# A change to a kernel

A Trainium2 kernel in raw Bass. Each change is traced through the code before it is run; then its result is given, and at the end why.

## The inputs

From the reference program:

~~~python
kernel_name = 'mk_xattn_ffn_d1_seqx_r2_d8ec2c'
~~~

The reference program's inputs, by name, type and shape:

~~~text
x: float32 [8, 100, 512]
ctx_1024: float32 [8, 722, 512]
L0_xattn_in_proj_w: float32 [1536, 512]
L0_xattn_in_proj_b: float32 [1536]
L0_xattn_out_proj_w: float32 [512, 512]
L0_xattn_out_proj_b: float32 [512]
L0_xattn_wq: float32 [512, 512]
L0_xattn_bq: float32 [512]
L0_xattn_wk: float32 [512, 512]
L0_xattn_bk: float32 [512]
L0_xattn_wv: float32 [512, 512]
L0_xattn_bv: float32 [512]
L0_xattn_w1: float32 [2048, 512]
L0_xattn_b1: float32 [2048]
L0_xattn_w2: float32 [512, 2048]
L0_xattn_b2: float32 [512]
L0_xattn_g1: float32 [512]
L0_xattn_be1: float32 [512]
L0_xattn_g2: float32 [512]
L0_xattn_be2: float32 [512]
L0_xattn_g3: float32 [512]
L0_xattn_be3: float32 [512]
L0_ffn_Wg: float32 [512, 8]
L0_ffn_w1: float32 [512, 2048]
L0_ffn_w2: float32 [2048, 512]
~~~

## The kernel

This version passes the check below. Parts that the changes do not touch are left out, as marked.

~~~python
from contextlib import ExitStack
import concourse.bass as bass
from concourse import mybir
F32 = mybir.dt.float32
F32R = mybir.dt.float32r
ALU = mybir.AluOpType
ACT = mybir.ActivationFunctionType
AX = mybir.AxisListType
P = 128
B, T, D = 8, 100, 512
M = 722
FF = 2048
NE = 8
N = B * T
HALF = N // 2
HB = B // 2
KC = D // P
# ... lines 18 to 26 left out
SCALE = 1.0 / float(D) ** 0.5
WARM_UP = 11
U_Q, U_K, U_VO, S_CQ, S_CK, U_A, U_CV = range(7)
# ... lines 30 to 50 left out
POS = {nh: i for i, nh in enumerate(ORDER)}
# ... lines 52 to 58 left out
assert all(POS[n, 0] > at for at, n in SPLIT_AT.items() if n in LAST)
# ... lines 60 to 75 left out
def build(nc, x, ctxt, ctxn, wvo, wts, consts, g3, be3, out):
    with ExitStack() as ctx:
        def sem(name):
            return ctx.enter_context(nc.semaphore(name))
        base = 16512
        at = {}
        for name, size in (("X", 2 * KC * N * 4), ("R1", 2 * KC * N * 4), ("R2", 29696), ("R3", B * D * 4),
                           ("R4", 2 * KC * 724 * 4), ("R5", 2 * MC * D * 4), ("R6", KC * M * 4 + MC * D * 4),
                           ("W", 5 * KC * D * 4), ("C", 2976)):
            at[name] = base
            base += (size + 31) // 32 * 32
        def sb(name, region, offset, shape, dt=F32):
            return nc.alloc_sbuf_tensor_at(name, shape, dt, offset=at[region] + offset)
        HS = KC * HALF * 4
        def halves(name, region, dt=F32R, start=0, step=2 * HS):
            return [sb(name + str(h), region, start + step * h, [P, KC, HALF], dt) for h in range(2)]
        XH = halves("XH", "X")
        XL = halves("XL", "X", start=HS)
        XS = halves("XS", "X", F32)
        XT = halves("XT", "X", F32, HS)
        xn = [sb("xn%d" % h, "X", 2 * HS * h, [T, HB, D]) for h in range(2)]
        qT = halves("qT", "R1", F32)
        kT = halves("kT", "R1", F32, HS)
        AH = halves("AH", "R1")
        AL = halves("AL", "R1", start=HS)
        AT = halves("AT", "R1", F32, HS)
        QH = halves("QH", "R2")
        QL = halves("QL", "R2", start=HS)
        acc = halves("acc", "R2", F32, step=HS)
        tok = sb("tok", "R3", 0, [T, B, D])
        CTS = KC * 724 * 4
        ctH = [sb("ctH0", "R4", 0, [P, KC, 724], F32R), sb("ctH1", "R2", 0, [P, KC, 724], F32R)]
        ctL = [sb("ctL0", "R4", CTS, [P, KC, 724], F32R), sb("ctL1", "R3", 0, [P, KC, 724], F32R)]
        cnH = sb("cnH", "R5", 0, [P, MC, D], F32R)
        cnL = sb("cnL", "R5", MC * D * 4, [P, MC, D], F32R)
        prob = [sb("prob0", "R2", 4 * HS, [T, MC * P]), sb("prob1", "R2", 2 * HS, [T, MC * P])]
# ... lines 112 to 118 stand in the diff
        g3b = sb("g3b", "R5", 0, [P, D])
        be3b = sb("be3b", "R5", 2048, [P, D])
        glog = sb("glog", "R5", 4096, [2 * NE, N])
        outb = sb("outb", "R5", 8192, [T, B, D])
        ctR = sb("ctR", "R6", 0, [P, KC, M])
        cnR = sb("cnR", "R6", KC * M * 4, [P, MC, D])
        wat = [("W", 0), ("W", 16384), ("R6", 0), ("R5", 8192)]
        WH = [sb("WH%d" % i, r, o, [P, KC, D], F32R) for i, (r, o) in enumerate(wat)]
        WL = [sb("WL%d" % i, r, o + 8192, [P, KC, D], F32R) for i, (r, o) in enumerate(wat)]
        WR = sb("WR", "W", 32768, [P, KC, D])
        VH, VL = [sb(name, "R4", o, [P, KC, D], F32R) for name, o in (("VH", 0), ("VL", 8192))]
        OH, OL = [sb(name, "R1", o, [P, KC, D], F32R) for name, o in (("OH", 0), ("OL", 8192))]
        VR, OR = [sb(name, "R2", o, [P, KC, D]) for name, o in (("VR", 0), ("OR", 8192))]
        off = [0]
        def small(name, shape, dt=F32):
            size = 4
            for s in shape[1:]:
                size *= s
            t = sb(name, "C", off[0], shape, dt)
            off[0] += (size + 31) // 32 * 32
            return t
        ident = small("ident", [P, P])
        cst = small("cst", [P, C_ALL])
# ... lines 142 to 156 stand in the diff
        veps = small("veps", [T, HB])
        rstd = small("rstd", [T, B])
        nmr = small("nmr", [T, B])
        nhalf = small("nhalf", [T, HB])
        smx = small("smx", [T, B])
        snb = small("snb", [T, B])
        ssum = small("ssum", [T, B])
        srec = small("srec", [T, B])
        cshift = small("cshift", [T, B])
        gl, gtop, gexp = [sb(name, "R5", o, [T, B, NE]) for name, o in (("gl", 7296), ("gtop", 7552), ("gexp", 7808))]
        gsm = small("gsm", [T, 8, B])
        assert off[0] <= 2976, off[0]
        ps = ctx.enter_context(nc.psum_tensor("ps", [P, 8, 512], F32))
# ... lines 170 to 202 left out
        stats_ready = sem("stats_ready")
        nmr_ready = sem("nmr_ready")
        tok_ready = sem("tok_ready")
        to_tok = sem("to_tok")
        to_feat = sem("to_feat")
        x_affine = sem("x_affine")
        x_high, x_ready = sem("x_high"), sem("x_ready")
        s_scores, s_max, s_exp, s_norm = sem("s_scores"), sem("s_max"), sem("s_exp"), sem("s_norm")
        s_probT, s_probT_sb = sem("s_probT"), sem("s_probT_sb")
        s_att, s_att_high, s_att_low = sem("s_att"), sem("s_att_high"), sem("s_att_low")
        qk_made = sem("qk_made")
        qk_high, qk_low = sem("qk_high"), sem("qk_low")
# ... lines 215 to 222 stand in the diff
        c_att_sb = sem("c_att_sb")
        c_attT, c_attT_high, c_attT_low = sem("c_attT"), sem("c_attT_high"), sem("c_attT_low")
        g_rows, g_rows_sb, g_cols, g_shift = sem("g_rows"), sem("g_rows_sb"), sem("g_cols"), sem("g_shift")
        g_exp, g_weight = sem("g_exp"), sem("g_weight")
        out_ready = sem("out_ready")
        def half(t, h, k):
            return t[h][:, k, :]
        def tokens(t, b):
            return t[b // HB][:, :, b % HB * T:(b % HB + 1) * T]
        def wait_w_low(eng, n, k):
            if n == U_VO:
                eng.wait_ge(vo_low, k + 1)
# ... lines 235 to 253 left out
        def raw(ap):
            return ap.bitcast(F32)
        operand = {}
        for n in range(NU):
            operand[n] = (XH, XL)
# ... lines 259 to 357 left out
                sp.dma_start(out[b], outb[:, b, :]).then_inc(stored, 16)
            last = (KC - 1) * P
            for i, (a, c) in enumerate(((0, last), (last, D))):
                for b in range(HB, B, 2):
                    sp.wait_ge(out_ready, HB * i + b + 2)
                    sp.dma_start(out[b:b + 2, :, a:c].rearrange("b t d -> t b d"),
                                 outb[:, b:b + 2, a:c]).then_inc(stored, 16)
            sp.wait_ge(stored, 16 * B)
        @block.gpsimd
        def _(pool):
            pool.memset(ident[:, :], 0.0).then_inc(pool_step, 1)
            pool.wait_ge(pool_step, 1)
# ... lines 370 to 378 stand in the diff
            pool.memset(cnR[:, MC - 1, :], 0.0).then_inc(pads_set, 1)
            def inverse_deviation(i, h):
                pool.wait_ge(stats_ready, i + 1)
                if i >= 1:
                    pool.wait_ge(rstd_ready, i)
                pool.tensor_scalar(veps[:, :], mv[:, HB * h:HB * (h + 1), 1], EPS, None,
                                   ALU.add).then_inc(pool_step, 1)
                pool.wait_ge(pool_step, i + 3)
                pool.tensor_tensor(rstd[:, HB * h:HB * (h + 1)], veps[:, :], nhalf[:, :],
                                   ALU.pow).then_inc(rstd_ready, 1)
            def split_weights(n, chunks=range(KC)):
                for k in chunks:
                    pool.wait_ge(w_high, KC * LOADED.index(n) + k + 1)
                    pool.tensor_tensor(WL[SLOT[n]][:, k, :], WR[:, k, :], raw(WH[SLOT[n]][:, k, :]),
                                       ALU.subtract).then_inc(w_low_pool, 1)
            def split_cn(b, i):
                pool.wait_ge(cn_high, 3 * b + i + 1)
                pool.tensor_tensor(cnL[:, 2 * i:2 * i + 2, :], cnR[:, 2 * i:2 * i + 2, :],
                                   raw(cnH[:, 2 * i:2 * i + 2, :]), ALU.subtract).then_inc(cn_low_pool, 1)
            def split_o(k):
                pool.wait_ge(o_high, k + 1)
                pool.tensor_tensor(OL[:, k, :], OR[:, k, :], raw(OH[:, k, :]), ALU.subtract).then_inc(o_low_pool, 1)
# ... lines 401 to 428 left out
            for b in range(B):
                pool.tensor_tensor(tok[:, b, :], tok[:, b, :], be3b[0:T, :], ALU.add).then_inc(xres_ready, 1)
# ... lines 431 to 438 left out
        def _(pe):
            def unit(n, h, groups=range(KC)):
                at = POS[n, h]
                mh, ml = operand[n]
                for e in groups:
                    pn, ph = ORDER[at - 1]
# ... lines 445 to 455 left out
                    elif at >= 1:
# ... lines 457 to 460 left out
                    dst = ps[:, bank(n, h, e), 0:HALF]
                    for k in range(KC):
                        if e == 0:
                            wait_operand(pe, n, h, k)
                        if e == 0 and h == 0:
                            wait_w_low(pe, n, k)
                        wh = WH[SLOT[n]][:, k, e * P:(e + 1) * P]
                        wl = WL[SLOT[n]][:, k, e * P:(e + 1) * P]
                        pe.matmul(dst, wh, half(mh, h, k), start=(k == 0), stop=False)
                        pe.matmul(dst, wh, half(ml, h, k), start=False, stop=False)
                        mm = pe.matmul(dst, wl, half(mh, h, k), start=False, stop=(k == KC - 1))
                    mm.then_inc(gemm_done, 1)
            def to_features(i, h, tiles):
                pe.wait_ge(tok_ready, 8 * i + HB * (h + 1))
                if i == 0 and h == 1:
# ... lines 476 to 481 stand in the diff
                    mm.then_inc(to_feat, 1)
            def to_tokens(i, h, n, src, chunks=range(KC)):
                for k in chunks:
                    pe.wait_ge(dve_evac, dve_count(n, h, k))
                    if (i, h, k) == (4, 1, KC - 1):
                        pe.wait_ge(out_ready, 2 * HB)
                    for j in range(HB):
                        if k:
                            pass
                        elif i == 2 and h == 0:
                            pe.wait_ge(*((c_exp, B) if j < 2 else (c_probT_low, B)))
                        elif i == 4 and h == 1:
# ... lines 494 to 498 left out
                        mm = pe.transpose(ps[0:T, 4 + j, k * P:(k + 1) * P], src[h][:, k, j * T:(j + 1) * T],
                                          ident[:, :])
                        if k == KC - 1 or (i, h, k) == (4, 1, KC - 2):
                            mm.then_inc(to_tok, 1)
            def self_scores(h):
                pe.wait_ge(act_evac, act_count(U_K, h, KC - 1))
                pe.wait_ge(x_ready, 2 * KC)
                for j in range(HB):
                    cols = slice(j * T, (j + 1) * T)
                    for k in range(KC):
                        mm = pe.matmul(ps[0:T, 4 + h, cols], qT[h][:, k, cols], kT[h][:, k, cols],
                                       start=(k == 0), stop=(k == KC - 1))
                mm.then_inc(s_scores, 1)
            def combine_weights(k):
# ... lines 513 to 517 left out
                for e in range(KC):
# ... lines 519 to 521 left out
                    mm = pe.matmul(dst, VL[:, k, cols], OH[:, k, :], start=False, stop=(k == KC - 1))
                    if k == KC - 1:
                        mm.then_inc(vo_made, 1)
            def combine_bias():
                pe.wait_ge(x_ready, 2 * KC)
                pe.wait_ge(u_o_ready, 1)
                for e in range(KC):
                    mm = pe.matmul(ps[:, 7, e:e + 1], u_o[:, e * P:(e + 1) * P], ones1[:, :], start=True, stop=True)
                mm.then_inc(vo_bias, 1)
            def combine_cross(k):
                wait_w_low(pe, S_CQ, k)
                wait_w_low(pe, S_CK, k)
                qh, ql = WH[SLOT[S_CQ]], WL[SLOT[S_CQ]]
                kh, kl = WH[SLOT[S_CK]], WL[SLOT[S_CK]]
                for e in range(KC):
                    if k == 0:
                        pe.wait_ge(dve_evac, dve_count(U_VO, 1, e))
                    dst, cols = ps[:, e, :], slice(e * P, (e + 1) * P)
                    pe.matmul(dst, qh[:, k, cols], kh[:, k, :], start=(k == 0), stop=False)
                    pe.matmul(dst, qh[:, k, cols], kl[:, k, :], start=False, stop=False)
                    mm = pe.matmul(dst, ql[:, k, cols], kh[:, k, :], start=False, stop=(k == KC - 1))
# ... lines 543 to 557 stand in the diff
                    pe.wait_ge(vob_ready, 1)
                for j in range(HB):
                    mm = pe.transpose(ps[0:T, 6 + h, j * T:(j + 1) * T], sprob[h][:, j, :], ident[0:T, 0:T])
                mm.then_inc(s_probT, 1)
            def self_attend(h):
                pe.wait_ge(s_probT_sb, h + 1)
                for k in range(KC):
                    if h == 0:
                        pe.wait_ge(act_evac, act_count(U_K, 1, k))
                    else:
                        pe.wait_ge(dve_evac, dve_count(U_VO, 0, k))
                    for j in range(HB):
# ... lines 570 to 587 stand in the diff
                if b % HB == 0:
                    pe.wait_ge(dve_evac, dve_count(U_A, b // HB, KC - 1))
                if b == 0:
                    pe.wait_ge(x_ready, 16)
                if b >= 1:
                    pe.wait_ge(c_exp, b)
                pe.wait_ge(pads_set, 3 if b == 0 else 5)
                qh, ql = tokens(AH, b), tokens(AL, b)
                for k in range(KC):
                    pe.wait_ge(ct_low, 2 * b + k // 2 + 1)
                    for i in range(2):
                        ch = ctH[b % 2][:, k, i * MH:i * MH + MW]
                        cl = ctL[b % 2][:, k, i * MH:i * MH + MW]
# ... lines 601 to 603 left out
                        mm = pe.matmul(dst, ql[:, k, :], ch, start=False, stop=(k == KC - 1))
                mm.then_inc(c_scores, 1)
            def cross_prob_transpose(b):
                pe.wait_ge(c_exp, b + 1)
                pe.wait_ge(pads_set, 6 if b == 0 else 7)
                if b == 0:
                    pe.wait_ge(c_col_sb, 1)
                if b >= 1:
                    pe.wait_ge(c_probT_low, b)
                for c in range(MC):
                    mm = pe.transpose(ps[:, 6 + c // 3, (c % 3) * T:(c % 3 + 1) * T],
                                      prob[b % 2][:, c * P:(c + 1) * P], ident[0:T, 0:T])
                mm.then_inc(c_probT, 1)
# ... lines 617 to 629 left out
            def cross_attend_transpose(b):
# ... lines 631 to 635 left out
                for k in range(KC):
                    mm = pe.transpose(ps[:, 3, k * T:(k + 1) * T], utok[:, b % 2, k * P:(k + 1) * P],
                                      ident[0:T, 0:T])
                mm.then_inc(c_attT, 1)
            def gate_rows(h):
                pe.wait_ge(x_ready, 32)
                for k in range(KC):
                    pe.matmul(ps[0:2 * NE, 4 + h, 0:HALF], wgS[:, k, :], half(XH, h, k), start=(k == 0), stop=False)
                    mm = pe.matmul(ps[0:2 * NE, 4 + h, 0:HALF], wgS[:, k, :], half(XL, h, k), start=False,
                                   stop=(k == KC - 1))
                mm.then_inc(g_rows, 1)
            def gate_columns():
                pe.wait_ge(g_rows_sb, 2)
                for b in range(B):
                    mm = pe.matmul(ps[0:T, 6, b * NE:(b + 1) * NE], glog[:, b * T:(b + 1) * T], fold[:, :],
                                   start=True, stop=True)
                mm.then_inc(g_cols, 1)
# ... lines 653 to 662 left out
            unit(U_Q, 0)
            to_features(0, 1, tiles[1])
            unit(U_K, 0)
            unit(U_Q, 1)
            self_scores(0)
            unit(U_K, 1)
            self_prob_transpose(0)
            combine_bias()
            self_scores(1)
            self_attend(0)
            unit(U_VO, 0, [0, 1, 2])
            self_prob_transpose(1)
            unit(U_VO, 0, [3])
# ... lines 676 to 683 stand in the diff
            combine_cross(1)
            combine_cross(2)
# ... lines 686 to 694 stand in the diff
            unit(U_A, 1, [2, 3])
            cross_prob_transpose(0)
            cross_scores(1)
            for b in range(B):
                cross_attend(b)
                if b + 1 < B:
                    cross_prob_transpose(b + 1)
                if b + 2 < B:
                    cross_scores(b + 2)
                else:
                    unit(U_CV, 0, [[0, 1], [2, 3]][b + 2 - B])
                cross_attend_transpose(b)
# ... lines 707 to 747 left out
        def _(act):
            def split_weights(n, k):
# ... lines 750 to 760 left out
                act.activation(WH[SLOT[n]][:, k, :], WR[:, k, :], ACT.Copy).then_inc(w_high, 1)
            def split_ct(b, i):
# ... lines 763 to 767 left out
                act.activation(ctH[b % 2][:, 2 * i:2 * i + 2, 0:M], ctR[:, 2 * i:2 * i + 2, :],
                               ACT.Copy).then_inc(ct_high, 1)
            def split_cn(b, i):
# ... lines 771 to 773 left out
                act.activation(cnH[:, 2 * i:2 * i + 2, :], cnR[:, 2 * i:2 * i + 2, :],
                               ACT.Copy).then_inc(cn_high, 1)
            def unit(n, h, groups=range(KC)):
                for e in groups:
                    src = ps[:, bank(n, h, e), 0:HALF]
# ... lines 779 to 781 left out
                    if kind == "fp32":
                        dst, col = (qT, C_BQ) if n == U_Q else (kT, C_BK)
                        act.activation(half(dst, h, e), src, ACT.Identity,
                                       bias=cst[:, col + e:col + e + 1]).then_inc(act_evac, 1)
                    elif kind == "split":
                        act.activation(half(AH, h, e), src, ACT.Identity, bias=gv[:, e:e + 1]).then_inc(act_evac, 1)
                    elif kind == "relu_bias":
                        col = C_B1 + KC * ((n - U_F) // 2) + e
                        act.activation(half(AT, h, e), src, ACT.Relu, bias=cst[:, col:col + 1])
                        act.activation(half(AH, h, e), src, ACT.Relu,
                                       bias=cst[:, col:col + 1]).then_inc(act_evac, 1)
                    elif kind == "relu":
                        act.activation(half(AH, h, e), src, ACT.Relu).then_inc(act_evac, 1)
# ... lines 795 to 797 left out
            def normalise(i, h, dst):
                act.wait_ge(nmr_ready, 2 * i + h + 1)
                for j in range(HB // 2, HB):
                    b = HB * h + j
                    src = tok[:, b, :] if i in (0, 3) else ps[0:T, 4 + j, :]
                    act.activation(dst[:, j, :], src, ACT.Identity, bias=nmr[:, b:b + 1],
                                   scale=rstd[:, b:b + 1]).then_inc(tok_ready, 1)
            def norm_features(i, h):
                for k in range(KC):
                    act.wait_ge(to_feat, 8 * i + KC * h + (KC if i == 2 else k + 1))
                    src = ps[:, k if (i, h) == (0, 0) else 4 + k, 0:HALF]
                    if i in (0, 3):
                        act.activation(half(XH, h, k), src, ACT.Copy).then_inc(x_high, 1)
                        continue
                    gc, bc = (C_G1, C_E1) if i == 1 else (C_G2, C_E2)
                    gain, shift = cst[:, gc + k:gc + k + 1], cst[:, bc + k:bc + k + 1]
                    if k % 2:
                        act.wait_ge(x_affine, 4 * (i - 1) + 2 * h + k // 2 + 1)
                        act.activation(half(XH, h, k), half(XT, h, k), ACT.Copy).then_inc(x_high, 1)
                        continue
                    act.activation(half(XT, h, k), src, ACT.Identity, bias=shift, scale=gain)
                    act.activation(half(XH, h, k), src, ACT.Identity, bias=shift,
                                   scale=gain).then_inc(x_high, 1)
            def self_exp(h):
                act.wait_ge(s_max, h + 1)
                for j in range(HB):
                    b = HB * h + j
                    ex = act.activation(sprob[h][:, j, :], ps[0:T, 4 + h, j * T:(j + 1) * T], ACT.Exp,
                                        bias=snb[:, b:b + 1], scale=SCALE, accum_out=ssum[:, b:b + 1])
                ex.then_inc(s_exp, 1)
            def self_probT(h):
                act.wait_ge(s_probT, h + 1)
                act.activation(sprobT[h][:, :, :].rearrange("p a b -> p (a b)"), ps[0:T, 6 + h, 0:HALF],
                               ACT.Copy).then_inc(s_probT_sb, 1)
            def self_attended(h):
# ... lines 833 to 842 stand in the diff
                    act.wait_ge(c_probT, b - 1)
                act.activation(prob[b % 2][:, 0:M].rearrange("p (i m) -> p i m", i=2), ps[0:T, 4:6, 0:MH],
                               ACT.Exp, bias=snb[:, b:b + 1], scale=SCALE,
                               accum_out=ssum[:, b:b + 1]).then_inc(c_exp, 1)
            def cross_probT(b):
                act.wait_ge(c_probT, b + 1)
                if b >= 2:
                    act.wait_ge(c_chunk, MC * (b - 1))
                act.activation(ptH[b % 2][:, :].rearrange("p (i m) -> p i m", i=2), ps[:, 6:8, 0:3 * T],
                               ACT.Copy).then_inc(c_probT_high, 1)
            def cross_attended(b):
                act.wait_ge(c_chunk, MC * (b + 1))
# ... lines 855 to 857 left out
                act.activation(utok[:, b % 2, :], ps[0:T, 2, :], ACT.Copy,
                               scale=srec[:, b:b + 1]).then_inc(c_att_sb, 1)
            def cross_attendedT(b):
                act.wait_ge(c_attT, b + 1)
                act.activation(tokens(AH, b), ps[:, 3, 0:KC * T].rearrange("p (k t) -> p k t", k=KC),
                               ACT.Copy).then_inc(c_attT_high, 1)
            tiles = [tok[:, 0:HB, :], tok[:, HB:B, :]]
            tiles2 = [tok2[:, 0:HB, :], tok2[:, HB:B, :]]
            def split_vo(k):
                act.wait_ge(vo_loaded[k], 32)
                act.activation(VH[:, k, :], VR[:, k, :], ACT.Copy).then_inc(v_high, 1)
                act.activation(OH[:, k, :], OR[:, k, :], ACT.Copy).then_inc(o_high, 1)
# ... lines 870 to 875 left out
            norm_features(0, 0)
            split_weights(U_Q, 2)
            split_weights(U_Q, 3)
            for e in range(KC):
                act.wait_ge(vo_made, e + 1)
                act.activation(WH[SLOT[U_VO]][:, e, :], ps[:, 4 + e, :], ACT.Copy).then_inc(vo_high, 1)
            act.wait_ge(consts_loaded, 16)
            act.activation(wgS[:, :, 0:NE], cst[:, C_WG:C_ALL].rearrange("p (k e) -> p k e", k=KC),
                           ACT.Copy).then_inc(small_high, 1)
            normalise(0, 1, tiles[1])
            unit(U_Q, 0)
            norm_features(0, 1)
            unit(U_K, 0)
            split_ct(0, 0)
            unit(U_Q, 1)
            self_exp(0)
            split_ct(0, 1)
            unit(U_K, 1)
            self_probT(0)
            self_exp(1)
            self_attended(0)
            unit(U_VO, 0, [0, 1, 2])
            self_probT(1)
            unit(U_VO, 0, [3])
# ... lines 900 to 907 stand in the diff
            split_cn(0, 2)
            act.wait_ge(qk_made, KC)
# ... lines 910 to 920 stand in the diff
            cross_exp(0)
            unit(U_A, 1, [2, 3])
            cross_probT(0)
            split_ct(2, 0)
            cross_exp(1)
            split_ct(2, 1)
            for b in range(B):
                if b + 1 < B:
                    split_cn(b + 1, 0)
                    split_cn(b + 1, 1)
                cross_attended(b)
                if b + 1 < B:
# ... lines 933 to 946 left out
            norm_features(2, 0)
            unit(U_F, 0)
            normalise(2, 1, xn[1])
            norm_features(2, 1)
# ... lines 951 to 955 left out
            norm_features(3, 0)
# ... lines 957 to 961 left out
            norm_features(3, 1)
            unit(U_M + 2, 0, [2, 3])
            unit(U_M, 1)
            for h in range(2):
                act.wait_ge(g_rows, h + 1)
                act.activation(glog[:, h * HALF:(h + 1) * HALF], ps[0:2 * NE, 4 + h, 0:HALF],
                               ACT.Copy).then_inc(g_rows_sb, 1)
# ... lines 969 to 976 left out
        def _(dve):
# ... lines 978 to 982 left out
            def split_weights(n, k):
                dve.wait_ge(w_high, KC * LOADED.index(n) + k + 1)
                dve.tensor_tensor(WL[SLOT[n]][:, k, :], WR[:, k, :], raw(WH[SLOT[n]][:, k, :]),
                                  ALU.subtract).then_inc(w_low, 1)
            def split_ct(b, i):
                dve.wait_ge(ct_high, 2 * b + i + 1)
                dve.tensor_tensor(ctL[b % 2][:, 2 * i:2 * i + 2, 0:M], ctR[:, 2 * i:2 * i + 2, :],
                                  raw(ctH[b % 2][:, 2 * i:2 * i + 2, 0:M]), ALU.subtract).then_inc(ct_low, 1)
            def split_cn(b, i):
                dve.wait_ge(cn_high, 3 * b + i + 1)
                dve.tensor_tensor(cnL[:, 2 * i:2 * i + 2, :], cnR[:, 2 * i:2 * i + 2, :],
                                  raw(cnH[:, 2 * i:2 * i + 2, :]), ALU.subtract).then_inc(cn_low, 1)
            def unit(n, h, groups=range(KC)):
                for e in groups:
                    src = ps[:, bank(n, h, e), 0:HALF]
# ... lines 998 to 1002 left out
                    if kind == "split":
                        dve.scalar_tensor_tensor(out=half(AL, h, e), in0=src, scalar=gv[:, e:e + 1],
                                                 in1=raw(half(AH, h, e)), op0=ALU.add,
                                                 op1=ALU.subtract).then_inc(dve_evac, 1)
                    elif kind == "relu_bias":
                        dve.tensor_tensor(half(AL, h, e), half(AT, h, e), raw(half(AH, h, e)),
                                          ALU.subtract).then_inc(dve_evac, 1)
                    elif kind == "relu":
                        dve.scalar_tensor_tensor(out=half(AL, h, e), in0=src, scalar=0.0, in1=raw(half(AH, h, e)),
                                                 op0=ALU.max, op1=ALU.subtract).then_inc(dve_evac, 1)
                    elif kind in ("residual", "down_residual"):
                        col = C_CBV if n == U_CV else C_B2
                        bias = vob[:, e:e + 1] if n == U_VO else cst[:, col + e:col + e + 1]
                        dst = XS if kind == "residual" else acc
                        settle(dve.scalar_tensor_tensor(out=half(dst, h, e), in0=src,
                                                        scalar=bias,
                                                        in1=raw(half(XH, h, e)), op0=ALU.add, op1=ALU.add))
                        dve.tensor_tensor(half(dst, h, e), half(dst, h, e), raw(half(XL, h, e)),
                                          ALU.add).then_inc(dve_evac, 1)
                    elif kind == "down_first":
                        dve.tensor_copy(half(acc, h, e), src).then_inc(dve_evac, 1)
                    elif kind == "down_add":
                        dve.wait_ge(dve_evac, dve_count(n - 2, h, e))
                        dve.tensor_tensor(half(acc, h, e), src, half(acc, h, e), ALU.add).then_inc(dve_evac, 1)
# ... lines 1027 to 1029 left out
            def bias_product(u, w, col, n, ready, chunks=range(KC)):
                for k in chunks:
# ... lines 1032 to 1034 left out
                    if k == 0:
                        ins = dve.tensor_scalar(u[:, :], w[:, 0, :], b, None, ALU.mult)
                    else:
                        ins = dve.scalar_tensor_tensor(out=u[:, :], in0=w[:, k, :], scalar=b, in1=u[:, :],
                                                       op0=ALU.mult, op1=ALU.add)
# ... lines 1040 to 1061 left out
            def normalise(i, h, dst):
                dve.wait_ge(rstd_ready, {0: h, 1: 2 + h, 2: 4 + h, 3: 7 + 2 * h}[i] + 1)
                cols = slice(HB * h, HB * (h + 1))
                dve.scalar_tensor_tensor(out=nmr[:, cols], in0=mv[:, cols, 0], scalar=-1.0, in1=rstd[:, cols],
                                         op0=ALU.mult, op1=ALU.mult).then_inc(nmr_ready, 1)
                for j in range(HB // 2):
                    b = HB * h + j
                    src = tok[:, b, :] if i in (0, 3) else ps[0:T, 4 + j, :]
                    dve.tensor_scalar(dst[:, j, :], src, mv[:, b, 0:1], rstd[:, b:b + 1], ALU.subtract,
                                      ALU.mult).then_inc(tok_ready, 1)
            def affine_features(i, h, chunks=(1, 3)):
                gc, bc = (C_G1, C_E1) if i == 1 else (C_G2, C_E2)
                for k in chunks:
                    dve.wait_ge(to_feat, 8 * i + KC * h + (KC if i == 2 else k + 1))
                    dve.tensor_scalar(half(XT, h, k), ps[:, 4 + k, 0:HALF], cst[:, gc + k:gc + k + 1],
                                      cst[:, bc + k:bc + k + 1], ALU.mult, ALU.add).then_inc(x_affine, 1)
# ... lines 1078 to 1086 stand in the diff
                                         ps[0:T, 4 + h, 0:HALF].rearrange("p (j s) -> p j s", j=HB), AX.X, ALU.max))
                dve.tensor_scalar(snb[:, HB * h:HB * (h + 1)], smx[:, HB * h:HB * (h + 1)], -SCALE, None,
                                  ALU.mult).then_inc(s_max, 1)
            def self_normalise(h):
                dve.wait_ge(s_exp, h + 1)
                settle(dve.reciprocal(srec[:, HB * h:HB * (h + 1)], ssum[:, HB * h:HB * (h + 1)]))
                for j in range(HB):
                    b = HB * h + j
                    nm = dve.tensor_scalar(sprob[h][:, j, :], sprob[h][:, j, :], srec[:, b:b + 1], None, ALU.mult)
                nm.then_inc(s_norm, 1)
            def self_attended(h):
                for k in range(KC):
                    dve.wait_ge(s_att_high, KC * h + k + 1)
                    dve.tensor_tensor(half(QL, h, k), ps[:, k, 0:HALF], raw(half(QH, h, k)),
                                      ALU.subtract).then_inc(s_att_low, 1)
            def cross_max(b):
                dve.wait_ge(c_scores, b + 1)
                settle(dve.tensor_reduce(smx[:, b:b + 1], ps[0:T, 4:6, 0:MH], AX.XY, ALU.max))
                settle(dve.tensor_scalar(smx[:, b:b + 1], smx[:, b:b + 1], cshift[:, b:b + 1], -SCALE, ALU.add,
                                         ALU.mult))
                dve.scalar_tensor_tensor(out=snb[:, b:b + 1], in0=cshift[:, b:b + 1], scalar=SCALE,
                                         in1=smx[:, b:b + 1], op0=ALU.mult, op1=ALU.add).then_inc(c_max, 1)
            def cross_probT(b):
                dve.wait_ge(c_probT_high, b + 1)
                dve.tensor_tensor(ptL[b % 2][:, :].rearrange("p (i m) -> p i m", i=2), ps[:, 6:8, 0:3 * T],
                                  raw(ptH[b % 2][:, :].rearrange("p (i m) -> p i m", i=2)),
                                  ALU.subtract).then_inc(c_probT_low, 1)
# ... lines 1114 to 1116 left out
            def cross_attendedT(b):
                dve.wait_ge(c_attT_high, b + 1)
                dve.tensor_tensor(tokens(AL, b), ps[:, 3, 0:KC * T].rearrange("p (k t) -> p k t", k=KC),
                                  raw(tokens(AH, b)), ALU.subtract).then_inc(c_attT_low, 1)
            def last_scale(h, js):
                dve.wait_ge(stats_ready, 7 + 2 * h)
                dve.wait_ge(gb_loaded, 32)
                for j in js:
                    b = HB * h + j
                    z = dve.scalar_tensor_tensor(out=tok2[:, b, :], in0=ps[0:T, 4 + j, :], scalar=mv[:, b, 0:1],
                                                 in1=g3b[0:T, :], op0=ALU.subtract, op1=ALU.mult)
                settle(z)
            def last_residual(h, js):
                dve.wait_ge(rstd_ready, 6 + 2 * h + 1)
                dve.wait_ge(xres_ready, HB * (h + 1))
                for j in js:
                    b = HB * h + j
                    z = dve.scalar_tensor_tensor(out=tok[:, b, :], in0=tok2[:, b, :], scalar=rstd[:, b:b + 1],
                                                 in1=tok[:, b, :], op0=ALU.mult, op1=ALU.add)
                settle(z)
            def last_norm(h, first, second, third):
# ... lines 1138 to 1154 left out
                norm_features(3, h)
                unit(*third, [2, 3])
            def gate_top():
# ... lines 1158 to 1162 left out
                dve.tensor_tensor(gexp[:, :, :], gl[:, :, :], gtop[:, :, 0:1].to_broadcast([T, B, NE]),
                                  ALU.subtract).then_inc(g_shift, 1)
                dve.tensor_tensor(gsm[:, 0, :], gtop[:, :, 1], gtop[:, :, 0], ALU.subtract).then_inc(g_shift, 1)
            def gate_weights():
                dve.wait_ge(g_exp, 1)
                settle(dve.tensor_reduce(gsm[:, 1, :], gexp[:, :, :], AX.X, ALU.add))
                settle(dve.reciprocal(gsm[:, 2, :], gsm[:, 1, :]))
                settle(dve.tensor_tensor(gsm[:, 3, :], gsm[:, 0, :], gsm[:, 2, :], ALU.mult))
                settle(dve.tensor_tensor(gsm[:, 4, :], gsm[:, 2, :], gsm[:, 3, :], ALU.add))
                settle(dve.tensor_scalar(gsm[:, 4, :], gsm[:, 4, :], F32_EPS, None, ALU.max))
                settle(dve.reciprocal(gsm[:, 5, :], gsm[:, 4, :]))
                settle(dve.tensor_tensor(gsm[:, 2, :], gsm[:, 2, :], gsm[:, 5, :], ALU.mult))
                settle(dve.tensor_tensor(gsm[:, 3, :], gsm[:, 3, :], gsm[:, 5, :], ALU.mult))
                dve.tensor_tensor(gsm[:, 6, :], gsm[:, 2, :], gsm[:, 3, :], ALU.add).then_inc(g_weight, 1)
            def finish(h, chunks, before):
                dve.wait_ge(g_weight, 1)
                cols = slice(chunks[0] * P, (chunks[-1] + 1) * P)
                for j in range(HB):
                    b = HB * h + j
                    dve.wait_ge(to_tok, before + j + 1)
                    dve.scalar_tensor_tensor(out=outb[:, b, cols], in0=ps[0:T, 4 + j, cols],
                                             scalar=gsm[:, 6, b:b + 1], in1=tok[:, b, cols], op0=ALU.mult,
                                             op1=ALU.add).then_inc(out_ready, 1)
            tiles = [tok[:, 0:HB, :], tok[:, HB:B, :]]
            tiles2 = [tok2[:, 0:HB, :], tok2[:, HB:B, :]]
            def split_v(k):
                dve.wait_ge(v_high, k + 1)
                dve.tensor_tensor(VL[:, k, :], VR[:, k, :], raw(VH[:, k, :]), ALU.subtract).then_inc(v_low, 1)
            def split_o(k):
                dve.wait_ge(o_high, k + 1)
                dve.tensor_tensor(OL[:, k, :], OR[:, k, :], raw(OH[:, k, :]), ALU.subtract).then_inc(o_low, 1)
# ... lines 1194 to 1201 left out
            norm_features(0, 0)
            for k in range(KC // 2, KC):
                dve.wait_ge(w_high, k + 1)
                dve.tensor_tensor(WL[SLOT[U_Q]][:, k, :], WR[:, k, :], raw(WH[SLOT[U_Q]][:, k, :]),
                                  ALU.subtract).then_inc(w0_low, 1)
            for e in range(KC):
                dve.wait_ge(vo_high, e + 1)
                dve.tensor_tensor(WL[SLOT[U_VO]][:, e, :], ps[:, 4 + e, :], raw(WH[SLOT[U_VO]][:, e, :]),
                                  ALU.subtract).then_inc(vo_low, 1)
# ... lines 1211 to 1213 left out
            norm_features(0, 1)
            dve.wait_ge(small_high, 1)
            dve.tensor_tensor(wgS[:, :, NE:2 * NE], cst[:, C_WG:C_ALL].rearrange("p (k e) -> p k e", k=KC),
                              raw(wgS[:, :, 0:NE]), ALU.subtract).then_inc(small_low, 1)
# ... lines 1218 to 1221 left out
            settle(dve.tensor_tensor(qk[:, :], cst[:, C_CBQ:C_CBQ + KC], cst[:, C_CBK:C_CBK + KC], ALU.mult))
            dve.tensor_reduce(qks[:, 0:1], qk[:, :], AX.X, ALU.add).then_inc(qks_ready, 1)
# ... lines 1224 to 1228 left out
            dve.tensor_tensor(vob[:, :], ps[:, 7, 0:KC], cst[:, C_BO:C_BO + KC], ALU.add).then_inc(vob_ready, 1)
            self_max(1)
            self_attended(0)
            self_normalise(1)
            dve.wait_ge(vob_ready, 1)
            unit(U_VO, 0, [0, 1])
            bias_product(u_k, WR, C_CBQ, S_CK, u_k_ready, [0])
            unit(U_VO, 0, [2])
            bias_product(u_k, WR, C_CBQ, S_CK, u_k_ready, [1])
            unit(U_VO, 0, [3])
            bias_product(u_k, WR, C_CBQ, S_CK, u_k_ready, [2, 3])
            self_attended(1)
            statistics(0, 0)
# ... lines 1242 to 1257 stand in the diff
            split_cn(0, 1)
            split_cn(0, 2)
            for e in range(KC):
                dve.wait_ge(qk_high, e + 1)
                dve.tensor_tensor(WL[SLOT[U_A]][:, e, :], ps[:, e, :], raw(WH[SLOT[U_A]][:, e, :]),
                                  ALU.subtract).then_inc(qk_low, 1)
            affine_features(1, 1)
            norm_features(1, 1)
            unit(U_A, 0)
            unit(U_A, 1, [0])
            split_ct(1, 0)
            unit(U_A, 1, [1])
            dve.wait_ge(c_col, 1)
            dve.tensor_copy(cshift[:, :], ps[0:T, 6, 0:B]).then_inc(c_col_sb, 1)
            dve.wait_ge(c_col_sb, 1)
# ... lines 1273 to 1299 left out
            affine_features(2, 0)
            norm_features(2, 0, [0, 1])
            unit(U_CV, 1, [3])
            norm_features(2, 0, [2, 3])
# ... lines 1304 to 1309 left out
            affine_features(2, 1)
            unit(U_F + 1, 0, [1])
            norm_features(2, 1, [0, 1, 2])
            unit(U_F + 1, 0, [2])
            norm_features(2, 1, [3])
# ... lines 1315 to 1371 left out
~~~

## The check

Each version is built for the chip and then run in the instruction-level simulator with its race detector on. The run must end, and the outputs must be finite and agree with the reference within bounds. A version can fail by a data race, a semaphore race, a deadlock, NaN or inf, wrong values, a read of memory that it has not written, or a refusal by the build. The simulator fills memory that was never written with NaN and refuses most reads of bytes that still belong to an earlier tile.

## Change 1, to the kernel above

~~~diff
--- before.py
+++ after.py
@@ -112,7 +112,7 @@
         ptH = [sb("ptH0", "R3", CTS, [P, MC * T], F32R), sb("ptH1", "R2", 2 * HS + 3072, [P, MC * T], F32R)]
         ptL = [sb("ptL0", "R3", CTS + 2400, [P, MC * T], F32R), sb("ptL1", "R2", 2 * HS + 5472, [P, MC * T], F32R)]
         utok = sb("utok", "R2", 2 * HS + 7872, [T, 2, D])
-        crow = sb("crow", "R3", CTS, [2, N])
+        keyX = [sb("keyX0", "R2", 4 * HS, [P, HALF]), sb("keyX1", "R2", 2 * HS + 7872, [P, HALF])]
         sprob = [sb("sprob%d" % h, "R5", 1600 * h, [T, HB, T]) for h in range(2)]
         sprobT = [sb("sprobT%d" % h, "R5", 3200 + 1600 * h, [T, HB, T]) for h in range(2)]
         tok2 = sb("tok2", "R4", 0, [T, B, D])
@@ -142,15 +142,12 @@
         u_o = sb("u_o", "R2", 16384, [P, D])
         u_q = sb("u_q", "R2", 25600, [P, D])
         u_k = sb("u_k", "R2", 27648, [P, D])
-        keyS = small("keyS", [P, KC, 2], F32R)
         gv = small("gv", [P, 2 * KC])
         qk = small("qk", [P, KC])
-        qks = small("qks", [P, 2])
-        qk2 = small("qk2", [2, 1])
+        qks = small("qks", [P, 1])
         ones1 = small("ones1", [P, 1])
         wgS = small("wgS", [P, KC, 2 * NE], F32R)
         vob = small("vob", [P, KC])
-        ones2 = small("ones2", [2, 1])
         fold = small("fold", [2 * NE, NE])
         bnst = small("bnst", [T, B, 6])
         mv = small("mv", [T, B, 2])
@@ -215,8 +212,8 @@
         u_o_ready, u_q_ready, u_k_ready = sem("u_o_ready"), sem("u_q_ready"), sem("u_k_ready")
         qks_ready = sem("qks_ready")
         gv_made, gv_ready = sem("gv_made"), sem("gv_ready")
-        key_high, key_low = sem("key_high"), sem("key_low")
-        c_row, c_row_sb, c_col, c_col_sb = sem("c_row"), sem("c_row_sb"), sem("c_col"), sem("c_col_sb")
+        key_step, key_ready = sem("key_step"), sem("key_ready")
+        c_col, c_col_sb = sem("c_col"), sem("c_col_sb")
         c_scores, c_max, c_exp, c_rec = sem("c_scores"), sem("c_max"), sem("c_exp"), sem("c_rec")
         c_probT, c_probT_high, c_probT_low = sem("c_probT"), sem("c_probT_high"), sem("c_probT_low")
         c_chunk = sem("c_chunk")
@@ -370,9 +367,7 @@
             pool.affine_select(out=ident[:, :], in_=ident[:, :], compare_op=ALU.not_equal, fill=1.0, base=0,
                                pattern=[[-1, P]], channel_multiplier=1).then_inc(pool_step, 1)
             pool.memset(nhalf[:, :], -0.5)
-            pool.memset(ones2[:, :], 1.0)
             pool.memset(ones1[:, :], 1.0)
-            pool.memset(qks[:, 1:2], 0.0)
             pool.wait_ge(pool_step, 2)
             pool.tensor_tensor(fold[:, :], ident[0:2 * NE, 0:NE], ident[0:2 * NE, NE:2 * NE],
                                ALU.add).then_inc(pool_init, 1)
@@ -476,6 +471,8 @@
                     pe.wait_ge(vo_low, KC)
                 first = 0 if i == 0 and h == 0 else 4
                 for k in range(KC):
+                    if (i, h, k) == (1, 0, KC - 1):
+                        pe.wait_ge(gv_ready, 1)
                     for j in range(HB):
                         mm = pe.transpose(ps[:, first + k, j * T:(j + 1) * T], tiles[:, j, k * P:(k + 1) * P],
                                           ident[0:T, 0:T])
@@ -543,15 +540,16 @@
                     if k == KC - 1:
                         mm.then_inc(qk_made, 1)
             def combine_cross_bias():
+                pe.wait_ge(tok_ready, 8 + HB)
                 pe.wait_ge(u_q_ready, 1)
                 pe.wait_ge(qks_ready, 1)
                 pe.wait_ge(u_k_ready, 1)
                 for i, u in enumerate((u_k, u_q)):
                     for e in range(KC):
                         at = HALF + KC * i + e
-                        pe.matmul(ps[:, 7, at:at + 1], u[:, e * P:(e + 1) * P], ones1[:, :], start=True, stop=True)
-                at = HALF + 2 * KC
-                pe.matmul(ps[0:2, 7, at:at + 1], qks[:, :], ones1[:, :], start=True, stop=True).then_inc(gv_made, 1)
+                        mm = pe.matmul(ps[:, 7, at:at + 1], u[:, e * P:(e + 1) * P], ones1[:, :], start=True,
+                                       stop=True)
+                mm.then_inc(gv_made, 1)
             def self_prob_transpose(h):
                 pe.wait_ge(s_norm, h + 1)
                 if h == 1:
@@ -570,18 +568,12 @@
                         mm = pe.matmul(ps[:, k, j * T:(j + 1) * T], tok[:, HB * h + j, k * P:(k + 1) * P],
                                        sprobT[h][:, j, :], start=True, stop=True)
                     mm.then_inc(s_att, 1)
-            def key_bias_rows(h):
-                pe.wait_ge(key_low, 1)
+            def key_bias_columns():
                 pe.wait_ge(x_ready, 16)
-                for k in range(KC):
-                    pe.matmul(ps[0:2, 6 + h, 0:HALF], keyS[:, k, :], half(XH, h, k), start=(k == 0), stop=False)
-                    mm = pe.matmul(ps[0:2, 6 + h, 0:HALF], keyS[:, k, :], half(XL, h, k), start=False,
-                                   stop=(k == KC - 1))
-                mm.then_inc(c_row, 1)
-            def key_bias_columns():
-                pe.wait_ge(c_row_sb, 2)
                 for b in range(B):
-                    mm = pe.matmul(ps[0:T, 6, b:b + 1], crow[:, b * T:(b + 1) * T], ones2[:, :],
+                    if b % HB == 0:
+                        pe.wait_ge(key_ready, b // HB + 1)
+                    mm = pe.matmul(ps[0:T, 6, b:b + 1], keyX[b // HB][:, b % HB * T:(b % HB + 1) * T], ones1[:, :],
                                    start=True, stop=True)
                 mm.then_inc(c_col, 1)
             def cross_scores(b):
@@ -676,8 +668,8 @@
             self_attend(1)
             to_tokens(1, 0, U_VO, XS)
             unit(U_VO, 1, [0, 1, 2])
+            combine_cross_bias()
             to_features(1, 0, tiles[0])
-            combine_cross_bias()
             unit(U_VO, 1, [3])
             combine_cross(0)
             to_tokens(1, 1, U_VO, XS)
@@ -686,9 +678,7 @@
             combine_cross(3)
             to_features(1, 1, tiles[1])
             unit(U_A, 0)
-            key_bias_rows(0)
             unit(U_A, 1, [0])
-            key_bias_rows(1)
             cross_scores(0)
             unit(U_A, 1, [1])
             key_bias_columns()
@@ -833,10 +823,6 @@
                 for k in range(KC):
                     act.wait_ge(s_att, KC * h + k + 1)
                     act.activation(half(QH, h, k), ps[:, k, 0:HALF], ACT.Copy).then_inc(s_att_high, 1)
-            def key_bias_rows(h):
-                act.wait_ge(c_row, h + 1)
-                act.activation(crow[:, h * HALF:(h + 1) * HALF], ps[0:2, 6 + h, 0:HALF], ACT.Identity,
-                               bias=qk2[:, :]).then_inc(c_row_sb, 1)
             def cross_exp(b):
                 act.wait_ge(c_max, b + 1)
                 if b >= 2:
@@ -900,8 +886,6 @@
             self_attended(1)
             normalise(1, 0, tiles[0])
             norm_features(1, 0)
-            act.wait_ge(gv_ready, 1)
-            act.activation(keyS[:, :, 0], gv[:, KC:2 * KC], ACT.Copy).then_inc(key_high, 1)
             split_cn(0, 0)
             split_cn(0, 1)
             normalise(1, 1, tiles[1])
@@ -910,11 +894,9 @@
             for e in range(KC):
                 act.activation(WH[SLOT[U_A]][:, e, :], ps[:, e, :], ACT.Copy).then_inc(qk_high, 1)
             norm_features(1, 1)
+            act.wait_ge(gv_ready, 1)
             unit(U_A, 0)
-            act.wait_ge(gv_ready, 2)
             unit(U_A, 1, [0])
-            key_bias_rows(0)
-            key_bias_rows(1)
             split_ct(1, 0)
             unit(U_A, 1, [1])
             split_ct(1, 1)
@@ -1078,9 +1060,23 @@
             def norm_features(i, h, chunks=range(KC)):
                 for k in chunks:
                     dve.wait_ge(x_high, 8 * i + KC * h + k + 1)
+                    if i == 1:
+                        key_product(h, k)
                     src = (half(XT, h, k) if i in (1, 2) else
                            ps[:, k if (i, h) == (0, 0) else 4 + k, 0:HALF])
                     dve.tensor_tensor(half(XL, h, k), src, raw(half(XH, h, k)), ALU.subtract).then_inc(x_ready, 1)
+            def key_product(h, k):
+                key = gv[:, KC + k:KC + k + 1]
+                if k == 0:
+                    if h == 0:
+                        dve.wait_ge(gv_ready, 1)
+                    dve.tensor_scalar(keyX[h][:, :], half(XT, h, 0), key, qks[:, 0:1], ALU.mult,
+                                      ALU.add).then_inc(key_step, 1)
+                    return
+                dve.wait_ge(key_step, (KC - 1) * h + k)
+                dve.scalar_tensor_tensor(out=keyX[h][:, :], in0=half(XT, h, k), scalar=key, in1=keyX[h][:, :],
+                                         op0=ALU.mult, op1=ALU.add
+                                         ).then_inc(key_step if k < KC - 1 else key_ready, 1)
             def self_max(h):
                 dve.wait_ge(s_scores, h + 1)
                 settle(dve.tensor_reduce(smx[:, HB * h:HB * (h + 1)],
@@ -1242,16 +1238,14 @@
             unit(U_VO, 1, [0])
             normalise(1, 0, tiles[0])
             unit(U_VO, 1, [1, 2])
+            dve.wait_ge(gv_made, 1)
+            dve.tensor_copy(gv[:, :], ps[:, 7, HALF:HALF + 2 * KC]).then_inc(gv_ready, 1)
             affine_features(1, 0, [1])
             norm_features(1, 0, [0, 1])
+            affine_features(1, 0, [3])
+            norm_features(1, 0, [2])
             unit(U_VO, 1, [3])
-            dve.wait_ge(gv_made, 1)
-            dve.tensor_copy(gv[:, :], ps[:, 7, HALF:HALF + 2 * KC]).then_inc(gv_ready, 1)
-            dve.tensor_copy(qk2[:, :], ps[0:2, 7, HALF + 2 * KC:HALF + 2 * KC + 1]).then_inc(gv_ready, 1)
-            affine_features(1, 0, [3])
-            norm_features(1, 0, [2, 3])
-            dve.wait_ge(key_high, 1)
-            dve.tensor_tensor(keyS[:, :, 1], gv[:, KC:2 * KC], raw(keyS[:, :, 0]), ALU.subtract).then_inc(key_low, 1)
+            norm_features(1, 0, [3])
             statistics(1, HB)
             split_cn(0, 0)
             normalise(1, 1, tiles[1])
~~~

### Trace

1. Hunks in order.
 - `crow` (R3) goes; `keyX` arrives, two `[P, HALF]` F32 tiles in R2.
 - `keyS`, `qk2` and `ones2` go; `qks` shrinks to `[P, 1]`.
 - Semaphores `key_high`, `key_low`, `c_row`, `c_row_sb` go; `key_step`, `key_ready` come.
 - Pool loses the memsets of `ones2` and `qks[:, 1:2]`.
 - `to_features(1, 0)` gains a `gv_ready` wait at k = 3.
 - `combine_cross_bias` gains a `tok_ready` wait, drops its ninth matmul and moves before `to_features(1, 0)`.
 - `key_bias_rows` leaves PE and ACT; `key_bias_columns` reads `keyX` and `ones1` into bank 6.
 - ACT drops the `keyS` copy and waits `gv_ready` 1 before `unit(U_A, 0)`.
 - DVE gains `key_product`, and its order around `unit(U_VO, 1, [3])` changes.

2. Is the arithmetic the same? Before, the key vector times (XH + XL) was summed over partitions, plus the partition sum of `qks`. Now `keyX[p, t]` = sum over k of XT·key, plus `qks[p]` once, from the k = 0 `tensor_scalar` with `ALU.mult, ALU.add`. The matmul with `ones1` sums over 128 partitions. `key = gv[:, KC + k]` is the `u_q` half, since the loop is `(u_k, u_q)`, and the old `keyS` took the same half. Column b uses `keyX[b // HB]`, columns b % 4 · 100 up to +100; b = 0 gives 0:100, b = 5 gives keyX1 100:200, b = 7 gives 300:400. Output `ps[0:100, 6, b]` has the shape `cshift` copies. The values agree.

3. Who owns the keyX bytes? HS = 4·400·4 = 6400. keyX0 is R2 25600..27200; keyX1 is 20672..22272.
 - `u_q` is 25600..27648, so keyX0 lies on it. Its readers are the PE matmuls of `combine_cross_bias`; the last one does `mm.then_inc(gv_made, 1)`, and PE matmuls complete in program order. DVE waits `gv_made` 1 before copying `gv`, and `key_product(0, 0)` comes after that. Closed.
 - `prob[0]` is 25600..28672. Its data comes from `cross_exp(0)`, which waits `c_max` 1; `cross_max(0)` needs `cshift`, and DVE's `c_col_sb` follows `c_col`, the last read of keyX. Padding columns from 722 start at 28488, beyond 27200.
 - keyX1 lies on QL1 (19200..25600), apparently the low operand of `U_VO` half 1, though that assignment is left out. DVE reaches `norm_features(1, 1)` only after `unit(U_VO, 1, [3])`, whose source is that last product. It also lies on `utok`, written by `cross_attended(0)` after `c_chunk`, hence after `cross_prob_transpose(0)`, which waits `c_col_sb`. ptL1 ends exactly at 20672, and ctH1 ends at 11584.

4. XT and XL share bytes (both start at HS). Does `key_product` read XT before it is overwritten? It stands between the `x_high` wait and the `tensor_tensor` writing XL, on one in-order engine, so the read is issued first. The XL instruction reads the same XT bytes itself and rewrites them in place. For even k ACT writes XT, then XH, and increments `x_high` on the later one of a FIFO engine. For odd k DVE writes XT and increments `x_affine`; ACT waits for that, then increments `x_high`. Every XT read comes after the write of XT that it needs.

5. The same-engine read-after-write on keyX needs a wait or an explicit drain; the Trainium skill's Vector page says the automatic per-op DRAIN does not make one safe. Run the counts. h = 0: k = 0 makes `key_step` 1; k = 1 waits 1, makes 2; k = 2 waits 2, makes 3; k = 3 waits 3, makes `key_ready` 1. h = 1: k = 0 makes 4; k = 1 waits 3 + 1 = 4, makes 5; k = 2 waits 5, makes 6; k = 3 waits 6, makes `key_ready` 2. Each wait is exactly the total so far, and only DVE increments. `gv` is fenced by `gv_ready` 1 at (0, 0). `qks` was written by DVE; PE waited `qks_ready` before the matmul whose `gv_made` DVE awaited, so that write is landed.

6. Bank 7 in the moved `combine_cross_bias`. Before it, `to_tokens(1, 0)` filled banks 4..7, read by `normalise(1, 0)` on ACT (j = 2, 3) and DVE. The new wait is 8 + 4 = 12: eight increments from pass 0, four from (1, 0). `normalise(1, 1)` needs later PE work, so it cannot contribute. The bias then writes columns 400..407. `to_features(1, 0)` follows with k = 0, 1, 2 in banks 4, 5, 6, while DVE may be reading bank 7; k = 3 targets bank 7 and waits `gv_ready` 1. No bank conflict arises here.

7. Does that wait make a cycle? DVE: `normalise(1, 0)`, `unit(U_VO, 1, [1, 2])`, then wait `gv_made`. PE issues `unit(U_VO, 1, [0, 1, 2])` and then the bias, needing `tok_ready` 12 (ACT and DVE have passed), `u_k_ready` and `qks_ready` (earlier on DVE), and `u_q_ready`, whose producer is in left-out lines but cannot sit in the printed stretch between. DVE then gives `gv_ready`; `affine_features(1, 0, [1])` waits `to_feat` 10, `norm` k = 0, 1 wait `x_high` 9, 10. `affine [3]` waits `to_feat` 12, which PE can give now. `norm [2]` waits `x_high` 11: ACT k = 2 needs only `to_feat` 11. `unit(U_VO, 1, [3])` needs PE's group 3, right after `to_features`. Finally `x_high` 12 needs `x_affine` 2, already given. No cycle.

8. `key_bias_columns` writes bank 6. `to_features(1, 1)` last filled it; `x_ready` 16 follows ACT's and DVE's reads of banks 4..7. The bank of `U_A` comes from a left-out table; the old row product wrote bank 6 directly after `unit(U_A, 0)`. `cross_scores(0)` uses 4 and 5, and the next bank 6 write waits `c_col_sb`. `key_ready` 1 and 2 come from DVE before its `unit(U_A, 0)`, so nothing waits in a circle.

9. Removed waits: `gv_ready` 2 on ACT is now 1, matching the single increment, and stands before the first `bias=gv`. The printed waits on removed semaphores are all gone. Pool's left-out lines may wait on `gv_made`, still incremented once; a wait on `gv_ready` 2 there cannot be seen. How `to_tokens(1, 1)` waits for banks 4..7 is also left out, and `x_affine`, `x_high` and `x_ready` keep their totals.

10. Legality: `tensor_scalar` takes two `[P, 1]` F32 pointer scalars of one dtype, all SBUF at partition 0. The matmul is F32 by F32, and `ones1` is written by Pool before `pool_init`. The use of region C shrinks.

11. No fault was found in the printed lines. The riskiest access is keyX0 over `u_q`, closed by `dve.wait_ge(gv_made, 1)`; next is bank 7, closed by the `gv_ready` wait at k = 3. The remaining doubt is in unprinted waits. The forecast is that the version passes.

Verdict before the run: it passes the check (chance of passing: 86 in 100).

### Result

The version passed the check. It also gave the right result on a Trainium2 chip.

## Why change 1 passed

A near version failed with a data race:

~~~text
PsumBankConflict: PSUM bank conflict (core 0): DVE READ(ps) and the earlier PE WRITE(ps) both use PSUM bank 7, partitions 0-31, and nothing orders them: the earlier instruction is PE instruction #483 and engine DVE is only synchronized with PE instructions through #467.
Prior Instruction I-1076 :  PE Matmult out=[dt.float32@ps_set+3884:[[4096, 128], [1, 100]]] in=[dt.float32@ident_117_set:[[128, 100], [1, 100]], dt.float32@tok_75_set+1920:[[4096, 100], [1, 128]]] start_tensor_calc=True stop_tensor_calc=True is_transpose=True tile_size=(128, 128) tile_position=(0, 0)  update:S[to_feat]++1
[cut]
~~~

From that version to this one:

~~~diff
--- before.py
+++ after.py
@@ -472,4 +472,6 @@
                 first = 0 if i == 0 and h == 0 else 4
                 for k in range(KC):
+                    if (i, h, k) == (1, 0, KC - 1):
+                        pe.wait_ge(gv_ready, 1)
                     for j in range(HB):
                         mm = pe.transpose(ps[:, first + k, j * T:(j + 1) * T], tiles[:, j, k * P:(k + 1) * P],
~~~

The easiest place to break is PSUM bank 7. `combine_cross_bias` now runs before `to_features(1, 0, tiles[0])` and leaves its result in `ps[:, 7, HALF:HALF + 2 * KC]`. The transposes then take banks 4 to 7, so k = 3 writes columns 0 to 399 of bank 7 while DVE may still be reading columns 400 to 407 into `gv`. Disjoint columns do not help: the Trainium skill's PSUM page says engines collide by bank and quadrant.

The line that holds is `pe.wait_ge(gv_ready, 1)` at `(1, 0, KC - 1)`. DVE's copy increments `gv_ready`, so the k = 3 transposes start after that read.

The near version lacks only those two lines. Its message names a PE transpose at `ps_set+3884`, which is 7·512 + 300, so bank 7, j = 3. Its input offset 1920 is 3·512 + 3·128, so k = 3. DVE was synchronized through PE #467, likely the last bias matmul, and #483 lies 16 later, matching four chunks of four transposes. The DVE read is likely the `gv` copy, as the message does not print that instruction.

No cycle follows, because what DVE needs from PE to reach the copy, the `U_VO` groups and then `gv_made`, is issued before `to_features`.

The trace in hindsight. The forecast was right. Step 6 decided it: it named bank 7, k = 3 and the `gv_ready` wait, which is exactly what the near version lacks. Step 7 showed that the wait makes no cycle.

The `key_step` counts, the 12 for `tok_ready`, and the byte ranges of keyX0 (25600..27200) and keyX1 (20672..22272) recount correctly.

Steps 3, 7, 8 and 9 leaned partly on left-out lines: the low operand of `U_VO`, the producer of `u_q_ready`, the bank table, Pool's waits and the waits of `to_tokens(1, 1)`. The pass settles these for the checker; the chip gave the right result too.

To carry over. When a small matmul result is moved ahead of other PE work, check which later PE write falls in the same PSUM bank, even at other columns, and that it waits for the reader's semaphore. Then check that the reader can get there without that PE work.
